# A change to a kernel

A Trainium2 kernel in raw Bass. Each change is traced through the code before it is run; then its result is given, and at the end why.

## The inputs

From the reference program:

~~~python
kernel_name = 'mk_perceiver_d1_seqx_r8_3b6902'
~~~

The reference program's inputs, by name, type and shape:

~~~text
x: float32 [4, 128, 128]
ctx_1024: float32 [4, 2048, 128]
mask_BxSxS2_bk0: bool [4, 128, 2048]
L0_xattn_Wq: float32 [128, 128]
L0_xattn_bq: float32 [128]
L0_xattn_Wk: float32 [128, 128]
L0_xattn_bk: float32 [128]
L0_xattn_Wv: float32 [128, 128]
L0_xattn_bv: float32 [128]
L0_xattn_Wo: float32 [128, 128]
L0_xattn_bo: float32 [128]
L0_ffn_gate_W: float32 [128, 8]
L0_ffn_mlp_W1: float32 [4, 128, 512]
L0_ffn_mlp_b1: float32 [4, 512]
L0_ffn_mlp_W2: float32 [4, 512, 128]
L0_ffn_mlp_b2: float32 [4, 128]
L0_ffn_kan_ln_g0: float32 [4, 128]
L0_ffn_kan_ln_b0: float32 [4, 128]
L0_ffn_kan_sl_W0: float32 [4, 1024, 256]
L0_ffn_kan_sl_b0: float32 [4, 256]
L0_ffn_kan_ln_g1: float32 [4, 256]
L0_ffn_kan_ln_b1: float32 [4, 256]
L0_ffn_kan_sl_W1: float32 [4, 2048, 128]
L0_ffn_kan_sl_b1: float32 [4, 128]
~~~

## The kernel

This version passes the check below. Parts that the changes do not touch are left out, as marked.

~~~python
from contextlib import ExitStack
import concourse.bass as bass
from concourse import mybir
import numpy as np
F32 = mybir.dt.float32
I32 = mybir.dt.int32
U32 = mybir.dt.uint32
U8 = mybir.dt.uint8
ALU = mybir.AluOpType
ACT = mybir.ActivationFunctionType
AX = mybir.AxisListType.X
P = 128
B = 4
H = 8
HD = 16
VW = 32
KEYS = 2048
TILES = KEYS // P
TAIL = 4
HEAD = TILES - TAIL
CREDIT = 1
SBUFS = 3
EPS = 1e-5
NEG = 1e30
NORMS = 4
GROUPS = ((0, 0, 4), (1, 0, 3), (1, 3, 4), (2, 0, 2), (2, 2, 4), (3, 0, 2), (3, 2, 4))
EX = 8
E2 = 4
G = 8
GRID = np.linspace(-1.2, 0.2, G).astype(np.float32)
F = 512
F2 = 256
SLOTS = 160
ROUNDS = 4
ROWS = SLOTS * ROUNDS
REST = SLOTS - P
ZP = 120
BQ, BK, G0, B0, SB0, G1, B1, SB1, MB2, MB1, NV = 0, 1, 2, 6, 10, 18, 26, 34, 38, 42, 58
C_ID, C_U, C_PM, C_IOTA, C_EOFF, C_LT, C_POW, NC = 0, 128, 256, 264, 264 + SLOTS, 272 + SLOTS, 336 + SLOTS, 353 + SLOTS
def layer(nc, x, ctxT, mask, Wqkv, Wo, rows2, gateW, KW0, KW1, MW1, MW2, vecs, consts, out):
    y_table = nc.dram_tensor("y_table", [EX * ROWS, P], F32, kind="Internal").ap()
    with ExitStack() as ctx:
        def sb(name, shape, dt=F32):
            return ctx.enter_context(nc.sbuf_tensor(name, shape, dt))
        def sem(name):
            return ctx.enter_context(nc.semaphore(name))
        cst = sb("cst", [P, NC])
        vec = sb("vec", [P, NV])
        hvec = sb("hvec", [P, 32])
        wqkv = sb("wqkv", [P, 3, P])
        wq, wk, wv = (wqkv[:, i] for i in range(3))
        bq2 = sb("bq2", [P, 2])
        wo = sb("wo", [P, P])
        rows = sb("rows", [P, 2, P])
        gate = sb("gate", [P, EX])
        kw0 = sb("kw0", [P, E2, G, F2])
# ... lines 57 to 64 left out
        xs = sb("xs", [P, B, P])
        xb = sb("xb", [P, B, P])
        xn = sb("xn", [P, B, P])
# ... lines 68 to 77 left out
        flags = sb("flags", [P, B, TILES])
# ... lines 79 to 84 left out
        mxb = sb("mxb", [P, B, H])
# ... lines 86 to 116 left out
        ARENA = 31440
        arena = sb("arena", [P, ARENA])
        at = [0]
        def part(size, pattern=None, **kw):
            a = arena[:, at[0]:at[0] + size]
            at[0] += size
            return a.rearrange(pattern, **kw) if pattern else a
        S = part(SBUFS * H * TAIL * P, "p (u h k) -> p u h k", u=SBUFS, h=H)
        PT = part(2 * H * P, "p (u n) -> p u n", u=2)
        V = part(B * TAIL * H * VW, "p (b t h w) -> p b t h w", b=B, t=TAIL, h=H)
        QM = part(2 * B * P, "p (r b q) -> p r b q", r=2, b=B)
        kT = part(B * TAIL * P, "p (b n) -> p b n", b=B)
        ctx_t = part(B * TAIL * P, "p (b n) -> p b n", b=B)
        mask_f = part(B * KEYS // 4)
        mbias = part(B * TAIL * P, "p (b k) -> p b k", b=B)
# ... lines 132 to 138 left out
        xnT = PT[:, 0, 0:B * P]
        mask_u8 = mask_f.bitcast(U8).rearrange("p (b k) -> p b k", b=B)
        mask_i32 = mask_f.bitcast(I32).rearrange("p (b t w) -> p b t w", b=B, w=P // 4)
# ... lines 142 to 169 left out
        ident = cst[:, C_ID:C_ID + P]
        upper = cst[:, C_U:C_U + P]
        parity = cst[:, C_PM:C_PM + 2]
# ... lines 173 to 176 left out
        AA = ctx.enter_context(nc.psum_tensor("A", [P, 2048], F32))
        A = [AA[:, 0:1024], AA[:, 1024:2048]]
        BANK = [AA[:, j * 512:(j + 1) * 512] for j in range(4)]
        C = [ctx.enter_context(nc.psum_tensor(f"C{i}", [P, 512], F32)) for i in range(2)]
        D = [ctx.enter_context(nc.psum_tensor(f"D{i}", [P, 512], F32)) for i in range(2)]
        OV = D
        KV = [C, D]
        X = [C[0], C[1]]
        Z = [A[0][:, 0:512], A[0][:, 512:1024]]
        HID = [[a[:, 0:512], a[:, 512:1024]] for a in A]
        MEAN = A[1][:, 0:512]
        VAR = A[1][0:E2, 512:512 + SLOTS]
        Y = [d[:, 0:SLOTS + 1] for d in D]
        YN = X
        x_in = sem("x_in")
        cst_in = sem("cst_in")
        wqkv_in = sem("wqkv_in")
        vec_in = sem("vec_in")
        mask_in = sem("mask_in")
        mask_head_in = sem("mask_head_in")
# ... lines 197 to 210 left out
        xn_made = sem("xn_made")
        xnT_made = sem("xnT_made")
        xnT_kept = sem("xnT_kept")
        qT_made = sem("qT_made")
        bq_made = sem("bq_made")
        qm_first = sem("qm_first")
        qm_last = sem("qm_last")
        kv_made = sem("kv_made")
        kv_kept = sem("kv_kept")
        flags_made = sem("flags_made")
        anyq_made = sem("anyq_made")
        word_made = sem("word_made")
        bias_made = sem("bias_made")
        xb_made = sem("xb_made")
        scores_made = sem("scores_made")
        scores_kept = sem("scores_kept")
        batch_max = sem("batch_max")
        shifted = sem("shifted")
# ... lines 229 to 306 left out
        STORED = (EX - 1) * 32
        FAR = float(1 << 20)
        def last_round_stored(eng, r):
            eng.wait_ge(y_stored, r * STORED)
            eng.wait_ge(y_stored_last, r * 32)
        def tanh_bias(g):
            return float(-0.5 * GRID[g])
        block = ctx.enter_context(nc.Block())
        def tile_no(b, t):
            return b * TAIL + t
        LAST = (B - 1) * TAIL
        def kv_before(seq):
            return CREDIT + HEAD * (seq if seq < B else 2 * seq - B)
        def load_flags(eng):
            eng.wait_ge(word_made, 1)
            word = eng.value_load(word_i[0:1, 0:1])
            return [word & (1 << k) for k in range(B * TAIL)], word & (1 << (B * TAIL))
        def rows_kept(r, n):
            return (yn_kept_mlp if n < E2 else yn_kept_kan), r * E2 + n % E2 + 1
        def when(eng, flag, body, passed_over):
            with eng.If(flag > 0):
                body()
            with eng.Else():
                eng.drain()
                for s, n in passed_over:
                    eng.sem_inc(s, n)
        @block.sync
        def _(sp):
            sp.dma_start(xs[:], x).then_inc(x_in, 16)
            sp.dma_start(ctx_t[:, 0], ctxT[0, :, HEAD * P:]).then_inc(ctx_in[0], 16)
            sp.dma_start(cst[:], consts).then_inc(cst_in, 16)
            sp.dma_start(mask_u8[:, :, HEAD * P:], mask[:, :, HEAD * P:]).then_inc(mask_in, 16)
            sp.dma_start(mask_u8[:, :, 0:HEAD * P], mask[:, :, 0:HEAD * P]).then_inc(mask_head_in, 16)
            for b in range(1, B):
                sp.dma_start(ctx_t[:, b], ctxT[b, :, HEAD * P:]).then_inc(ctx_in[b], 16)
            sp.dma_start(gate[:], gateW).then_inc(ffn_in, 16)
            sp.dma_start(kw0[:], KW0).then_inc(ffn_in, 16)
            sp.dma_start(mw1[:], MW1).then_inc(ffn_in, 16)
            sp.dma_start(mw2[:], MW2).then_inc(ffn_in, 16)
            sp.wait_ge(ones_made, 4)
            for e in range(EX):
                sp.dma_start(y_table[e * ROWS + SLOTS:(e + 1) * ROWS, :].rearrange("(p r) w -> p r w", p=ZP),
                             zeros[0:ZP, 0:P].unsqueeze(1).broadcast_to([ZP, (ROWS - SLOTS) // ZP, P])).then_inc(rows_cleared, 16)
            tail, head = load_flags(sp)
            def stream(first):
                for seq in range(first, first + B):
                    with sp.Fori(0, HEAD) as i:
                        sp.wait_ge(h_kv, CREDIT + i + HEAD * seq)
                        sp.wait_ge(h_biased, CREDIT + i + HEAD * seq)
                        sp.dma_start(h_ctx, ctxT[seq % B, :, bass.ds(i * P, P)]).then_inc(h_in, 16)
                        sp.dma_start(h_mask_u8, mask[:, seq % B, bass.ds(i * P, P)]).then_inc(h_in, 16)
                sp.wait_ge(h_in, 32 * HEAD * (first + B))
            for first in (0, B):
                when(sp, head, lambda: stream(first), [(h_in, 32 * HEAD * B)])
            sp.wait_ge(o_tok, B)
            sp.dma_start(kw1, KW1).then_inc(kw1_in, 16)
            def store_round(off, row):
                for n in range(EX):
                    e = n
                    stored = y_stored if n < EX - 1 else y_stored_last
                    sp.wait_ge(*rows_kept(off, n))
                    sp.dma_start(y_table[bass.ds(row + e * ROWS, P), :], yn[:, n, 0]).then_inc(stored, 16)
                    sp.dma_start(y_table[bass.ds(row + e * ROWS + P, REST), :], yn[0:REST, n, 1]).then_inc(stored, 16)
            store_round(0, 0)
            sp.wait_ge(rows_cleared, 16 * EX)
            sp.wait_ge(over_made, 1)
            over = sp.value_load(over_i[0:1, 0:1])
            with sp.If(over > 0):
                with sp.Fori(1, ROUNDS) as r:
                    store_round(r, r * SLOTS)
            for i in range(B):
                sp.wait_ge(fin_made, i + 1)
                sp.dma_start(out[:, i], fin[:, i]).then_inc(out_done, 16)
            sp.wait_ge(out_done, 16 * B)
        @block.gpsimd
        def _(pool):
# ... lines 383 to 387 left out
            def rstd_step(j):
                n, lo, hi = GROUPS[j]
                pool.wait_ge(var_ready, j + 1)
                nc.gpsimd.tensor_scalar(vare[:, n, lo:hi], mv[:, n, lo:hi, 1], EPS, None, ALU.add).then_inc(eps_added, 1)
                pool.wait_ge(eps_added, j + 1)
                nc.gpsimd.tensor_tensor(rstd[:, n, lo:hi], vare[:, n, lo:hi], mhalf[:, lo:hi], ALU.pow).then_inc(rstd_made, 1)
            pool.wait_ge(ones_made, 2)
            rstd_step(0)
            pool.wait_ge(row_w_cleared, 1)
            nc.gpsimd.memset(row_w[:].rearrange("p a b -> p (a b)")[:, 0::E2 + 1], 1.0 / F2).then_inc(row_w_made, 1)
            pool.wait_ge(mask_in, 16)
            for b in range(B):
                nc.gpsimd.tensor_scalar(mbias[:, b], mask_u8[:, b, HEAD * P:], NEG, -NEG, ALU.mult, ALU.add).then_inc(bias_made, 1)
                if b == 1:
                    for v in (V.rearrange("p b t h w -> p (b t h) w"), h_V):
                        nc.gpsimd.memset(v[:, :, HD + 1:], 0.0).then_inc(pads_made, 1)
                        nc.gpsimd.memset(v[:, :, HD:HD + 1], 1.0).then_inc(pads_made, 1)
            pool.wait_ge(flags_made, 1)
            pool.wait_ge(bias_made, B)
            nc.gpsimd.memset(oT[:, 2:], 0.0).then_inc(oT_cleared, 1)
            for b in range(B):
                if b == 0:
                    pool.wait_ge(batch_max, 1)
                for h in range(H):
                    if h % 2 == 0:
                        pool.wait_ge(scores_kept, 4 * b + h // 2 + 1)
                    s = S[:, b % SBUFS, h]
                    nc.gpsimd.tensor_scalar(s, s, mxb[:, b, h:h + 1], None, ALU.subtract).then_inc(shifted, 1)
            pool.wait_ge(wo_in, 32)
            for b in range(B):
                nc.gpsimd.tensor_tensor(xb[:, b], xs[:, b], rows[:, 1], ALU.add).then_inc(xb_made, 1)
            for j in (1, 2):
                rstd_step(j)
            pool.wait_ge(x1_made, 2)
            for t in range(B - 1):
                pool.wait_ge(term_made, 2 * t + 2)
                if t:
                    pool.wait_ge(x2_last, t)
                nc.gpsimd.tensor_tensor(x2[:, 2:4], (x2 if t else x1)[:, 2:4], prod[:, 2 * t:2 * t + 2], ALU.add).then_inc(x2_last, 1)
            for j in range(3, len(GROUPS)):
                rstd_step(j)
# ... lines 429 to 446 left out
        def _(act):
            for s in (h_kvkept, h_Tkept):
                act.sem_inc(s, CREDIT)
            act.dma_start(wqkv[:], Wqkv).then_inc(wqkv_in, 16)
            act.dma_start(vec[:], vecs).then_inc(vec_in, 16)
            act.dma_start(wo[:], Wo).then_inc(wo_in, 16)
            act.dma_start(rows[:], rows2.partition_broadcast(P)).then_inc(wo_in, 16)
            act.wait_ge(vec_in, 16)
            def keep_keys_values(b):
                act.wait_ge(kv_made, b + 1)
                act.activation(kT[:, b], KV[b % 2][0][:, :], ACT.Identity, bias=vec[:, BK:BK + 1], scale=1.0
                               ).then_inc(kv_kept, 1)
                act.activation(V[:, b, :, :, 0:HD], KV[b % 2][1][:, :].rearrange("p (t h w) -> p t h w", t=TAIL, h=H),
                               ACT.Copy).then_inc(kv_kept, 1)
            keep_keys_values(0)
            act.wait_ge(xnT_made, 1)
            act.activation(xnT, D[0][:, :], ACT.Copy).then_inc(xnT_kept, 1)
            act.wait_ge(bq_made, 1)
            act.wait_ge(qT_made, 1)
            for p in range(2):
                act.activation(QM[:, p, 0:2], BANK[0][:, 0:2 * P].rearrange("p (b q) -> p b q", b=2), ACT.Identity,
                               bias=bq2[:, p:p + 1], scale=parity[:, p:p + 1]).then_inc(qm_first, 1)
            keep_keys_values(1)
            tail, head = load_flags(act)
            def stream(sums):
                for b in range(B):
                    seq = b + B * sums
                    with act.Fori(0, HEAD) as i:
                        act.wait_ge(h_kv, CREDIT + i + HEAD * seq + 1)
                        act.wait_ge(h_scores, CREDIT + i + HEAD * seq)
                        act.activation(h_kT, C[0][:, 0:P], ACT.Identity, bias=vec[:, BK:BK + 1], scale=1.0
                                       ).then_inc(h_kvkept, 1)
                        if sums:
                            act.wait_ge(h_mixed, CREDIT + i + HEAD * b)
                            act.activation(h_V[:, :, 0:HD], C[0][:, P:2 * P].rearrange("p (h w) -> p h w", h=H), ACT.Copy
                                           ).then_inc(h_kvkept, 1)
                            act.wait_ge(h_vec, CREDIT + i + HEAD * seq + 1)
                            act.activation(h_S, h_S, ACT.Exp).then_inc(h_probs, 1)
                            for g in range(2):
                                act.wait_ge(h_T, CREDIT + i * 2 + 2 * HEAD * b + g + 1)
                                act.activation(h_PT[:, g * 512:(g + 1) * 512], C[g][:, :], ACT.Copy).then_inc(h_Tkept, 1)
            def exponentials(k):
                def body():
                    if k >= 2:
                        act.wait_ge(mixed, k - 1)
                    for g in range(2):
                        act.wait_ge(probsT_made, 2 * k + g + 1)
                        act.activation(PT[:, k % 2, g * 512:(g + 1) * 512], C[g][:, :], ACT.Exp).then_inc(probsT_kept, 1)
                when(act, tail[k], body, [(probsT_kept, 2)])
            when(act, head, lambda: stream(False), [(h_kvkept, HEAD * B)])
            keep_keys_values(2)
            keep_keys_values(3)
            for k in range(B * TAIL):
                if k == LAST:
                    when(act, head, lambda: stream(True), [(h_kvkept, 2 * HEAD * B), (h_probs, HEAD * B), (h_Tkept, 2 * HEAD * B)])
                exponentials(k)
            act.wait_ge(onT_made, 1)
            act.activation(onT[:, 0:(B - 1) * P], C[0][:, 0:(B - 1) * P], ACT.Copy).then_inc(onT_kept, 1)
            act.wait_ge(onT_made, 2)
            act.activation(onT[:, (B - 1) * P:], A[0][:, 0:P], ACT.Copy).then_inc(onT_kept, 1)
            for s in range(B):
                act.wait_ge(xn1_made, s + 1)
# ... lines 509 to 549 left out
                def rows_out(n):
                    act.wait_ge(yn_made, r * EX + n + 1)
                    act.activation(yn[:, n, 0], YN[n % 2][:, 0:P], ACT.Copy)
                    act.activation(yn[0:REST, n, 1], YN[n % 2][0:REST, P:2 * P], ACT.Copy).then_inc(yn_kept_kan, 1)
# ... lines 554 to 573 left out
        def _(pe):
# ... lines 575 to 577 left out
            def keys_values(b):
                pe.wait_ge(ctx_in[b], 16)
                if b >= 2:
                    pe.wait_ge(kv_kept, 2 * (b - 1))
                k, v = KV[b % 2]
                mm(k[:, :], wk[:], ctx_t[:, b], start=True, stop=True)
                for t in range(TAIL):
                    last = mm(v[:, t * P:(t + 1) * P], ctx_t[:, b, t * P:(t + 1) * P], wv[:], start=True, stop=True)
                last.then_inc(kv_made, 1)
            pe.wait_ge(wqkv_in, 16)
            keys_values(0)
            pe.wait_ge(cst_in, 16)
            for b in range(B):
                pe.wait_ge(xn_made, b + 1)
                last = nc.tensor.transpose(D[0][:, b * P:(b + 1) * P], xn[:, b], ident)
            last.then_inc(xnT_made, 1)
            pe.wait_ge(xnT_kept, 1)
            for i in range(2):
                mm(BANK[2 * i][:, 0:2 * P], wq[:], xnT[:, 2 * i * P:2 * (i + 1) * P], start=True, stop=True).then_inc(qT_made, 1)
            def scores(b, u):
                if b == 0:
                    pe.wait_ge(qm_first, 2)
                    pe.wait_ge(kv_kept, 1)
                    if u == 1:
                        pe.wait_ge(qm_last, 2)
                elif u == 0:
                    pe.wait_ge(kv_kept, 2 * b + 1)
                if 4 * b + u >= 2:
                    pe.wait_ge(scores_kept, 4 * b + u - 1)
                for j in range(u % 2 * 2, u % 2 * 2 + 2):
                    last = mm(BANK[j], QM[32 * j:32 * j + 32, u // 2, b], kT[32 * j:32 * j + 32, b], start=True, stop=True)
                last.then_inc(scores_made, 1)
            scores(0, 0)
            scores(0, 1)
            pe.wait_ge(ones_made, 4)
            pe.wait_ge(flags_made, 1)
            mm(D[1][0:1, 0:B * TILES], ones[:, 0:1], flags[:].rearrange("p b t -> p (b t)"), start=True, stop=True
               ).then_inc(anyq_made, 1)
            scores(0, 2)
            scores(0, 3)
            pe.wait_ge(word_made, 1)
            keys_values(1)
            tail, head = load_flags(pe)
            def open_sums(b):
                mm(OV[b % 2][:, 0:256], zeros16[:, 0:P], zeros16[:, 0:256], start=True, stop=True, skip_group_check=True
                   ).then_inc(ov_zeroed, 1)
            def mix_heads(b, v, probsT):
                for h in range(H):
                    last = mm(OV[b % 2][VW * (h % 4):VW * (h % 4 + 1), (h // 4) * P:(h // 4 + 1) * P], v[:, h],
                              probsT[:, h * P:(h + 1) * P], start=False, stop=True, skip_group_check=True)
                return last
            def stream(sums):
                pe.wait_ge(kv_kept, 2 * B if sums else 4)
                pe.wait_ge(scores_kept, 4 * B if sums else 4)
                for b in range(B):
                    seq = b + B * sums
                    if sums:
                        if b:
                            pe.wait_ge(h_added, b)
                        open_sums(1)
                    with pe.Fori(0, HEAD) as i:
                        pe.wait_ge(h_in, i * 32 + 32 * (HEAD * seq + 1))
                        pe.wait_ge(h_kvkept, kv_before(seq) + i * (1 + sums))
                        if sums:
                            pe.wait_ge(h_Tkept, CREDIT + i * 2 + 2 * HEAD * b)
                            mm(C[0][:, 0:P], wk[:], h_ctx, start=True, stop=True)
                            mm(C[0][:, P:2 * P], h_ctx, wv[:], start=True, stop=True).then_inc(h_kv, 1)
                        else:
                            mm(C[0][:, 0:P], wk[:], h_ctx, start=True, stop=True).then_inc(h_kv, 1)
                        pe.wait_ge(h_kvkept, kv_before(seq) + i * (1 + sums) + 1 + sums)
                        pe.wait_ge(h_kept, CREDIT + i + HEAD * seq)
                        for h in range(H):
                            j = h % 4
                            last = mm(BANK[j][:, h // 4 * P:(h // 4 + 1) * P], QM[32 * j:32 * j + 32, h // 4, b], h_kT[32 * j:32 * j + 32],
                                      start=True, stop=True)
                        last.then_inc(h_scores, 1)
                        if sums:
                            pe.wait_ge(h_probs, i + HEAD * b + 1)
                            for g in range(2):
                                for j in range(4):
                                    last = nc.tensor.transpose(C[g][:, j * P:(j + 1) * P], h_S[:, 4 * g + j], ident)
                                last.then_inc(h_T, 1)
                            pe.wait_ge(h_Tkept, CREDIT + i * 2 + 2 * HEAD * b + 2)
                            mix_heads(1, h_V, h_PT).then_inc(h_mixed, 1)
                pe.wait_ge(h_kept, CREDIT + HEAD * B * (1 + sums))
            def transposes(k):
                b, t = divmod(k, TAIL)
                def body():
                    for g in range(2):
                        pe.wait_ge(shifted, H * b + 4 * g + 4)
                        if k:
                            pe.wait_ge(probsT_kept, 2 * k + g - 1)
                        for j in range(4):
                            last = nc.tensor.transpose(C[g][:, j * P:(j + 1) * P], S[:, b % SBUFS, 4 * g + j, t * P:(t + 1) * P], ident)
                        last.then_inc(probsT_made, 1)
                when(pe, tail[k], body, [(probsT_made, 2)])
            def mix(k):
                b, t = divmod(k, TAIL)
                if t == 0:
                    if b >= 2:
                        pe.wait_ge(oT_kept, b - 1)
                    if b == B - 1:
                        pe.wait_ge(h_added, B)
                    open_sums(b)
                def body():
                    pe.wait_ge(probsT_kept, 2 * k + 2)
                    mix_heads(b, V[:, b, t], PT[:, k % 2]).then_inc(mixed, 1)
                when(pe, tail[k], body, [(mixed, 1)])
            when(pe, head, lambda: stream(False), [(h_kv, HEAD * B), (h_scores, HEAD * B)])
            scores(1, 0)
            scores(1, 1)
            keys_values(2)
            scores(1, 2)
            keys_values(3)
            scores(1, 3)
            pe.wait_ge(kv_kept, 2 * B)
            pe.wait_ge(pads_made, 4)
            def to_queries(b):
                pe.wait_ge(oT_kept, b + 1)
                for g in range(2):
                    n = 2 * b + g
                    last = nc.tensor.transpose(A[1][:, n * P:(n + 1) * P], oT[:, b, g * P:(g + 1) * P], ident)
                last.then_inc(o_tok, 1)
            for k in range(B * TAIL):
                b, t = divmod(k, TAIL)
                if b + 2 < B:
                    scores(b + 2, t)
                if t == 0 and k:
                    mix(k - 1)
                if k == LAST:
                    pe.wait_ge(scores_kept, 4 * B)
                    pe.wait_ge(oT_kept, 2)
                    when(pe, head, lambda: stream(True),
                         [(h_kv, HEAD * B), (h_scores, HEAD * B), (h_T, 2 * HEAD * B), (h_mixed, HEAD * B)])
                    pe.wait_ge(h_added, B)
                    to_queries(0)
                    to_queries(1)
                transposes(k)
                if t:
                    mix(k - 1)
                if k == LAST + 2:
                    to_queries(2)
            mix(B * TAIL - 1)
            pe.wait_ge(on_made, B - 1)
            pe.wait_ge(probsT_kept, 2 * B * TAIL)
            for b in range(B - 1):
                last = nc.tensor.transpose(C[0][:, b * P:(b + 1) * P], on[:, b * P:(b + 1) * P], ident)
# ... lines 725 to 776 left out
                def means(n):
                    pe.wait_ge(z_kept, r * E2 + n + 1)
                    if n:
                        pe.wait_ge(zd_made, r * E2 + n)
                    for c in range(2):
                        last = mm(MEAN[:, 0:SLOTS], mean_w[:], zs[:, n, c], start=(c == 0), stop=(c == 1))
                    last.then_inc(mean_made, 1)
                def variances(n):
                    pe.wait_ge(zq_made, r * E2 + n + 1)
                    for c in range(2):
                        last = mm(VAR, row_w[:, n], zq[:, n, c], start=(n == 0 and c == 0), stop=(n == E2 - 1 and c == 1))
                    if n == E2 - 1:
                        last.then_inc(vars_made, 1)
                def spread(n):
                    if n == 0:
                        pe.wait_ge(inverse_made, r + 1)
                        pe.wait_ge(xe_kept, r * EX + EX)
                    if n >= 2:
                        pe.wait_ge(scaled, r * E2 + n - 1)
                    mm(X[n % 2][:, 0:SLOTS], spread_w[:, n], rsd, start=True, stop=True).then_inc(spread_made, 1)
# ... lines 797 to 807 left out
                def down(m):
                    if m >= 2:
                        pe.wait_ge(yT_kept, r * EX + m - 1)
                    for c in range(4):
                        pe.wait_ge(hid_kept, r * 16 + 4 * m + c + 1)
                        last = mm(Y[m % 2][:, 0:SLOTS], mw2[:, m, c], hT[:, m, c], start=(c == 0), stop=(c == 3))
                    last.then_inc(y_made, 1)
# ... lines 815 to 872 left out
        def _(dve):
# ... lines 874 to 877 left out
            def own(ins):
                count[0] += 1
                ins.then_inc(dv, 1)
            def own_done():
                dve.wait_ge(dv, count[0])
            def statistics(j, src):
                n, lo, hi = GROUPS[j]
                for b in range(lo, hi):
                    own(v.bn_stats(stats[:, n, b], src[:, b]))
                first = count[0] - (hi - lo)
                for b in range(lo, hi):
                    dve.wait_ge(dv, first + b - lo + 1)
                    i = v.bn_aggr(mv[:, n, b], stats[:, n, b])
                    if b < hi - 1:
                        own(i)
                    else:
                        i.then_inc(var_ready, 1)
            def normed(j, src, dst, made, blocks=None):
                n, lo, hi = GROUPS[j]
                own_done()
                dve.wait_ge(var_ready, j + 1)
                dve.wait_ge(rstd_made, j + 1)
                for b in (blocks or range(lo, hi)):
                    v.tensor_scalar(dst[:, b], src[:, b], mv[:, n, b, 0:1], rstd[:, n, b:b + 1], ALU.subtract, ALU.mult
                                    ).then_inc(made, 1)
            own(v.memset(mxh[:], -NEG))
            dve.wait_ge(x_in, 16)
            statistics(0, xs)
            normed(0, xs, xn, xn_made)
            dve.wait_ge(vec_in, 16)
            dve.wait_ge(cst_in, 16)
            v.tensor_scalar(bq2[:], parity, vec[:, BQ:BQ + 1], None, ALU.mult).then_inc(bq_made, 1)
            dve.wait_ge(mask_in, 16)
            own(v.tensor_reduce(flags[:, :, HEAD:], mask_i32[:, :, HEAD:], AX, ALU.max))
            dve.wait_ge(bq_made, 1)
            dve.wait_ge(qT_made, 2)
            for p in range(2):
                v.tensor_scalar(QM[:, p, 2:4], BANK[2][:, 0:2 * P].rearrange("p (b q) -> p b q", b=2), parity[:, p:p + 1], bq2[:, p:p + 1],
                                ALU.mult, ALU.add).then_inc(qm_last, 1)
            dve.wait_ge(mask_head_in, 16)
            own(v.tensor_reduce(flags[:, :, 0:HEAD], mask_i32[:, :, 0:HEAD], AX, ALU.max))
            own_done()
            v.tensor_scalar(flags[:], flags[:], 0.0, None, ALU.is_gt).then_inc(flags_made, 1)
            def keep_scores(b, u):
                dve.wait_ge(scores_made, 4 * b + u + 1)
                if u == 0:
                    dve.wait_ge(bias_made, b + 1)
                    if b >= SBUFS:
                        dve.wait_ge(probsT_made, 2 * TAIL * (b - SBUFS + 1))
                        dve.wait_ge(shifted, H * (b - SBUFS + 1))
                for h in (2 * u, 2 * u + 1):
                    start, top = (mxh[:, b, h:h + 1], mxb[:, b, h:h + 1]) if b else (-NEG, mx0[:, h:h + 1])
                    last = v.tensor_tensor_reduce(S[:, b % SBUFS, h], BANK[h % 4], mbias[:, b], 1.0, start, ALU.add, ALU.max, top)
                last.then_inc(scores_kept, 1)
            keep_scores(0, 0)
            keep_scores(0, 1)
            dve.wait_ge(anyq_made, 1)
            anyq = D[1][0:1, 0:B * TILES].rearrange("p (b t) -> p b t", b=B)
            own(v.tensor_copy(anyf[:, 0:B * TAIL].rearrange("p (b t) -> p b t", b=B), anyq[:, :, HEAD:]))
            own(v.tensor_reduce(anyf[:, B * TAIL:], anyq[:, :, 0:HEAD], mybir.AxisListType.XY, ALU.max))
# ... lines 938 to 940 left out
            own(v.tensor_reduce(word_f[:], anyf[:], AX, ALU.add))
            own_done()
            v.tensor_copy(word_i[:], word_f[:]).then_inc(word_made, 1)
            keep_scores(0, 2)
            keep_scores(0, 3)
            tail, head = load_flags(dve)
            def spread(ap, n):
                return ap.unsqueeze(2).broadcast_to([P, H, n])
            def stream(sums):
                for b in range(B):
                    seq = b + B * sums
                    with dve.Fori(0, HEAD) as i:
                        dve.wait_ge(h_in, i * 32 + 32 * (HEAD * seq + 1))
                        dve.wait_ge(h_vec, CREDIT + i + HEAD * seq)
                        v.tensor_scalar(h_bias, h_mask_u8, NEG, -NEG, ALU.mult, ALU.add).then_inc(h_biased, 1)
                        dve.wait_ge(h_scores, CREDIT + i + HEAD * seq + 1)
                        dve.wait_ge(h_biased, CREDIT + i + HEAD * seq + 1)
                        if sums:
                            dve.wait_ge(h_T, CREDIT + i * 2 + 2 * HEAD * b)
                        v.tensor_tensor(h_S.rearrange("p (r j) k -> p j r k", r=2),
                                        AA[:, :].rearrange("p (j r k) -> p j r k", j=4, k=P)[:, :, 0:2],
                                        h_bias.unsqueeze(1).unsqueeze(1).broadcast_to([P, 4, 2, P]), ALU.add).then_inc(h_kept, 1)
                        dve.wait_ge(h_kept, CREDIT + i + HEAD * seq + 1)
                        if sums:
                            v.tensor_tensor(h_S, h_S, spread(mxb[:, b], P), ALU.subtract).then_inc(h_vec, 1)
                        else:
                            v.tensor_reduce(mxt[:], h_S, AX, ALU.max).then_inc(h_max, 1)
                            dve.wait_ge(h_max, i + HEAD * b + 1)
                            v.tensor_tensor(mxh[:, b], mxh[:, b], mxt[:], ALU.max).then_inc(h_vec, 1)
                    if sums:
                        dve.wait_ge(h_mixed, CREDIT + HEAD * (b + 1))
                        v.tensor_tensor(oT[:, b], oT[:, b], OV[1][:, 0:256], ALU.add).then_inc(h_added, 1)
            def keep_sums(b):
                dve.wait_ge(ov_zeroed, b + 1)
                dve.wait_ge(mixed, TAIL * (b + 1))
                if b < 2:
                    dve.wait_ge(bias_made, B)
                    v.tensor_copy(oT[:, b], OV[b % 2][:, 0:256]).then_inc(oT_kept, 1)
                else:
                    dve.wait_ge(h_added, B)
                    v.tensor_tensor(oT[:, b], oT[:, b], OV[b % 2][:, 0:256], ALU.add).then_inc(oT_kept, 1)
            when(dve, head, lambda: stream(False),
                 [(h_biased, HEAD * B), (h_kept, HEAD * B), (h_vec, HEAD * B), (h_max, HEAD * B)])
            dve.wait_ge(scores_kept, 4)
            dve.wait_ge(h_vec, CREDIT + HEAD * B)
            v.tensor_tensor(mxb[:, 0], mx0[:], mxh[:, 0], ALU.max).then_inc(batch_max, 1)
            for b in range(1, B):
                for u in range(4):
                    keep_scores(b, u)
                if b >= 2:
                    keep_sums(b - 2)
            own(v.tensor_reduce(notwipe[:], flags[:], AX, ALU.max))
            v.tensor_copy(spread_w[:], ident[0:E2, 0:E2].unsqueeze(2).broadcast_to([E2, E2, P])).then_inc(spread_w_made, 1)
            own(v.tensor_scalar(hvec[:, 0:8], vec[:, G0:G0 + 8], 0.5, None, ALU.mult))
            own(v.tensor_scalar(hvec[:, 8:24], vec[:, G1:G1 + 16], 0.5, None, ALU.mult))
# ... lines 996 to 999 left out
            keep_sums(2)
            def reciprocals(lo, hi):
                dve.wait_ge(o_tok, hi)
                otok = A[1][:, lo * 256:hi * 256]
                own(v.tensor_scalar(den[:, lo:hi], otok.rearrange("p (b h w) -> p b h w", h=H, w=VW)[:, :, :, HD], 0.5, None, ALU.max))
                own_done()
                own(v.reciprocal(rden[:, lo:hi], den[:, lo:hi]))
            def divide(lo, hi):
                otok = A[1][:, lo * 256:hi * 256]
                own_done()
                own(v.tensor_tensor(rdw[:, lo:hi], rden[:, lo:hi], notwipe[:, lo:hi].unsqueeze(2).broadcast_to([P, hi - lo, H]), ALU.mult))
                own_done()
                own(v.tensor_tensor(on[:, lo * P:hi * P].rearrange("p (n w) -> p n w", w=HD),
                                    otok.rearrange("p (n w) -> p n w", w=VW)[:, :, 0:HD],
                                    rdw[:, lo:hi].rearrange("p b h -> p (b h)").unsqueeze(2).broadcast_to([P, (hi - lo) * H, HD]), ALU.mult))
            def skip_wiped(lo, hi):
                dve.wait_ge(wo_in, 32)
                own_done()
                for b in range(lo, hi):
                    v.scalar_tensor_tensor(on[:, b * P:(b + 1) * P], rows[:, 0], notwipe[:, b:b + 1], on[:, b * P:(b + 1) * P],
                                           ALU.mult, ALU.add).then_inc(on_made, 1)
            dve.wait_ge(shifted, H * B)
            reciprocals(0, B - 1)
            divide(0, B - 1)
            skip_wiped(0, B - 1)
# ... lines 1025 to 1140 left out
                def step(ins):
                    mine[0] += 1
                    ins.then_inc(fv, 1)
                def step_done(back=0):
                    dve.wait_ge(fv, off + (mine[0] - back))
# ... lines 1146 to 1149 left out
                def choose(n):
                    e = E2 + n if n < E2 else n - E2
                    if n >= 4:
                        dve.wait_ge(gathered, r * EX + n - 3)
                    for i in range(B):
                        v.tensor_scalar(onehot[:, n % 4, i], iota1, posm[:, i, e:e + 1], None, ALU.is_equal
                                        ).then_inc(onehot_made, 1)
# ... lines 1157 to 1164 left out
                def squares0(n, gs=(0, 4)):
                    for g in gs:
                        dve.wait_ge(t0_made, r * 8 + 2 * n + g // 4 + 1)
                        if n >= 2 and g == 0:
                            dve.wait_ge(z_made, r * E2 + n - 1)
                        t = T0[:, n % 2, g:g + 4]
                        v.tensor_tensor(SQ0[:, n % 2, g:g + 4, 0:SLOTS], t, t, ALU.mult).then_inc(sq0_made, 1)
# ... lines 1172 to 1178 left out
                def centre(n):
                    dve.wait_ge(mean_made, r * E2 + n + 1)
                    v.tensor_tensor(zd[:, n], zs[:, n], MEAN[:, 0:SLOTS].unsqueeze(1).broadcast_to([P, 2, SLOTS]), ALU.subtract
                                    ).then_inc(zd_made, 1)
                    dve.wait_ge(zd_made, r * E2 + n + 1)
                    v.tensor_tensor(zq[:, n], zd[:, n], zd[:, n], ALU.mult).then_inc(zq_made, 1)
                def keep_vars():
                    dve.wait_ge(vars_made, r + 1)
                    v.tensor_scalar(var, VAR, EPS, None, ALU.add).then_inc(vars_kept, 1)
                def invert():
                    dve.wait_ge(std_made, r + 1)
                    v.reciprocal(rsd, var).then_inc(inverse_made, 1)
                def scale(n):
                    dve.wait_ge(spread_made, r * E2 + n + 1)
                    v.tensor_tensor(zq[:, n], zd[:, n], X[n % 2][:, 0:SLOTS].unsqueeze(1).broadcast_to([P, 2, SLOTS]), ALU.mult
                                    ).then_inc(scaled, 1)
# ... lines 1195 to 1227 left out
                def rows_out(n):
                    dve.wait_ge(yn_made, r * EX + n + 1)
                    v.tensor_copy(yn[:, n, 0], YN[n % 2][:, 0:P])
                    v.tensor_copy(yn[0:REST, n, 1], YN[n % 2][0:REST, P:2 * P]).then_inc(yn_kept_mlp, 1)
# ... lines 1232 to 1311 left out
    def a(name):
        return np.asarray(i[name])
# ... lines 1314 to 1332 left out
def build(nc, arrays):
    args = []
    for name, value in arrays.items():
        args.append(nc.dram_tensor(name, value.shape, mybir.dt.from_np(value.dtype), kind="ExternalInput").ap())
    out = nc.dram_tensor("out", (B, P, P), F32, kind="ExternalOutput").ap()
    args[2] = args[2].bitcast(U8) if args[2].dtype != U8 else args[2]
    layer(nc, *args, out.rearrange("b q d -> q b d"))
# ... lines 1340 to 1348 left out
~~~

## The check

Each version is built for the chip and then run in the instruction-level simulator with its race detector on. The run must end, and the outputs must be finite and agree with the reference within bounds. A version can fail by a data race, a semaphore race, a deadlock, NaN or inf, wrong values, a read of memory that it has not written, or a refusal by the build. The simulator fills memory that was never written with NaN and refuses most reads of bytes that still belong to an earlier tile.

## Change 1, to the kernel above

~~~diff
--- before.py
+++ after.py
@@ -36,7 +36,7 @@
 REST = SLOTS - P
 ZP = 120
 BQ, BK, G0, B0, SB0, G1, B1, SB1, MB2, MB1, NV = 0, 1, 2, 6, 10, 18, 26, 34, 38, 42, 58
-C_ID, C_U, C_PM, C_IOTA, C_EOFF, C_LT, C_POW, NC = 0, 128, 256, 264, 264 + SLOTS, 272 + SLOTS, 336 + SLOTS, 353 + SLOTS
+C_ID, C_PM, C_FIRST, C_U, C_IOTA, C_EOFF, C_LT, C_POW, NC = 0, 128, 136, 136, 264, 264 + SLOTS, 272 + SLOTS, 336 + SLOTS, 353 + SLOTS
 def layer(nc, x, ctxT, mask, Wqkv, Wo, rows2, gateW, KW0, KW1, MW1, MW2, vecs, consts, out):
     y_table = nc.dram_tensor("y_table", [EX * ROWS, P], F32, kind="Internal").ap()
     with ExitStack() as ctx:
@@ -50,6 +50,7 @@
         wqkv = sb("wqkv", [P, 3, P])
         wq, wk, wv = (wqkv[:, i] for i in range(3))
         bq2 = sb("bq2", [P, 2])
+        warm = sb("warm", [P, 1])
         wo = sb("wo", [P, P])
         rows = sb("rows", [P, 2, P])
         gate = sb("gate", [P, EX])
@@ -189,6 +190,7 @@
         Y = [d[:, 0:SLOTS + 1] for d in D]
         YN = X
         x_in = sem("x_in")
+        ident_in = sem("ident_in")
         cst_in = sem("cst_in")
         wqkv_in = sem("wqkv_in")
         vec_in = sem("vec_in")
@@ -213,6 +215,7 @@
         xnT_kept = sem("xnT_kept")
         qT_made = sem("qT_made")
         bq_made = sem("bq_made")
+        qT_first = sem("qT_first")
         qm_first = sem("qm_first")
         qm_last = sem("qm_last")
         kv_made = sem("kv_made")
@@ -334,8 +337,9 @@
         def _(sp):
             sp.dma_start(xs[:], x).then_inc(x_in, 16)
             sp.dma_start(ctx_t[:, 0], ctxT[0, :, HEAD * P:]).then_inc(ctx_in[0], 16)
-            sp.dma_start(cst[:], consts).then_inc(cst_in, 16)
+            sp.dma_start(cst[:, 0:C_FIRST], consts[:, 0:C_FIRST]).then_inc(ident_in, 16)
             sp.dma_start(mask_u8[:, :, HEAD * P:], mask[:, :, HEAD * P:]).then_inc(mask_in, 16)
+            sp.dma_start(cst[:, C_FIRST:], consts[:, C_FIRST:]).then_inc(cst_in, 16)
             sp.dma_start(mask_u8[:, :, 0:HEAD * P], mask[:, :, 0:HEAD * P]).then_inc(mask_head_in, 16)
             for b in range(1, B):
                 sp.dma_start(ctx_t[:, b], ctxT[b, :, HEAD * P:]).then_inc(ctx_in[b], 16)
@@ -405,14 +409,6 @@
             pool.wait_ge(flags_made, 1)
             pool.wait_ge(bias_made, B)
             nc.gpsimd.memset(oT[:, 2:], 0.0).then_inc(oT_cleared, 1)
-            for b in range(B):
-                if b == 0:
-                    pool.wait_ge(batch_max, 1)
-                for h in range(H):
-                    if h % 2 == 0:
-                        pool.wait_ge(scores_kept, 4 * b + h // 2 + 1)
-                    s = S[:, b % SBUFS, h]
-                    nc.gpsimd.tensor_scalar(s, s, mxb[:, b, h:h + 1], None, ALU.subtract).then_inc(shifted, 1)
             pool.wait_ge(wo_in, 32)
             for b in range(B):
                 nc.gpsimd.tensor_tensor(xb[:, b], xs[:, b], rows[:, 1], ALU.add).then_inc(xb_made, 1)
@@ -452,21 +448,22 @@
             act.dma_start(wo[:], Wo).then_inc(wo_in, 16)
             act.dma_start(rows[:], rows2.partition_broadcast(P)).then_inc(wo_in, 16)
             act.wait_ge(vec_in, 16)
+            act.activation(warm[:], vec[:, 0:1], ACT.Exp)
             def keep_keys_values(b):
-                act.wait_ge(kv_made, b + 1)
+                act.wait_ge(kv_made, 2 * b + 1)
                 act.activation(kT[:, b], KV[b % 2][0][:, :], ACT.Identity, bias=vec[:, BK:BK + 1], scale=1.0
                                ).then_inc(kv_kept, 1)
+                act.wait_ge(kv_made, 2 * b + 2)
                 act.activation(V[:, b, :, :, 0:HD], KV[b % 2][1][:, :].rearrange("p (t h w) -> p t h w", t=TAIL, h=H),
                                ACT.Copy).then_inc(kv_kept, 1)
             keep_keys_values(0)
-            act.wait_ge(xnT_made, 1)
-            act.activation(xnT, D[0][:, :], ACT.Copy).then_inc(xnT_kept, 1)
             act.wait_ge(bq_made, 1)
-            act.wait_ge(qT_made, 1)
+            act.wait_ge(qT_first, 1)
             for p in range(2):
-                act.activation(QM[:, p, 0:2], BANK[0][:, 0:2 * P].rearrange("p (b q) -> p b q", b=2), ACT.Identity,
-                               bias=bq2[:, p:p + 1], scale=parity[:, p:p + 1]).then_inc(qm_first, 1)
+                act.activation(QM[:, p, 0], D[1][:, 0:P], ACT.Identity, bias=bq2[:, p:p + 1], scale=parity[:, p:p + 1]
+                               ).then_inc(qm_first, 1)
             keep_keys_values(1)
+            keep_keys_values(2)
             tail, head = load_flags(act)
             def stream(sums):
                 for b in range(B):
@@ -494,7 +491,6 @@
                         act.activation(PT[:, k % 2, g * 512:(g + 1) * 512], C[g][:, :], ACT.Exp).then_inc(probsT_kept, 1)
                 when(act, tail[k], body, [(probsT_kept, 2)])
             when(act, head, lambda: stream(False), [(h_kvkept, HEAD * B)])
-            keep_keys_values(2)
             keep_keys_values(3)
             for k in range(B * TAIL):
                 if k == LAST:
@@ -579,44 +575,47 @@
                 pe.wait_ge(ctx_in[b], 16)
                 if b >= 2:
                     pe.wait_ge(kv_kept, 2 * (b - 1))
+                if b == 3:
+                    pe.wait_ge(word_made, 1)
                 k, v = KV[b % 2]
-                mm(k[:, :], wk[:], ctx_t[:, b], start=True, stop=True)
+                mm(k[:, :], wk[:], ctx_t[:, b], start=True, stop=True).then_inc(kv_made, 1)
                 for t in range(TAIL):
                     last = mm(v[:, t * P:(t + 1) * P], ctx_t[:, b, t * P:(t + 1) * P], wv[:], start=True, stop=True)
                 last.then_inc(kv_made, 1)
             pe.wait_ge(wqkv_in, 16)
             keys_values(0)
-            pe.wait_ge(cst_in, 16)
+            pe.wait_ge(ident_in, 16)
             for b in range(B):
                 pe.wait_ge(xn_made, b + 1)
-                last = nc.tensor.transpose(D[0][:, b * P:(b + 1) * P], xn[:, b], ident)
-            last.then_inc(xnT_made, 1)
-            pe.wait_ge(xnT_kept, 1)
-            for i in range(2):
-                mm(BANK[2 * i][:, 0:2 * P], wq[:], xnT[:, 2 * i * P:2 * (i + 1) * P], start=True, stop=True).then_inc(qT_made, 1)
+                nc.tensor.transpose(D[0][:, b * P:(b + 1) * P] if b else BANK[0][:, 0:P], xn[:, b], ident).then_inc(xnT_made, 1)
+                if b == 1:
+                    pe.wait_ge(xnT_kept, 1)
+                    mm(D[1][:, 0:P], wq[:], xnT[:, 0:P], start=True, stop=True).then_inc(qT_first, 1)
+            pe.wait_ge(xnT_kept, 2)
+            mm(D[0][:, P:B * P], wq[:], xnT[:, P:B * P], start=True, stop=True).then_inc(qT_made, 1)
             def scores(b, u):
+                if 2 * b + u:
+                    pe.wait_ge(scores_kept, 2 * b + u)
                 if b == 0:
-                    pe.wait_ge(qm_first, 2)
-                    pe.wait_ge(kv_kept, 1)
-                    if u == 1:
-                        pe.wait_ge(qm_last, 2)
-                elif u == 0:
-                    pe.wait_ge(kv_kept, 2 * b + 1)
-                if 4 * b + u >= 2:
-                    pe.wait_ge(scores_kept, 4 * b + u - 1)
-                for j in range(u % 2 * 2, u % 2 * 2 + 2):
-                    last = mm(BANK[j], QM[32 * j:32 * j + 32, u // 2, b], kT[32 * j:32 * j + 32, b], start=True, stop=True)
+                    pe.wait_ge(qm_first, u + 1)
+                if b == 1 and u == 0:
+                    pe.wait_ge(qm_last, 2)
+                pe.wait_ge(kv_kept, 2 * b + 1)
+                for j in range(4):
+                    last = mm(BANK[j], QM[32 * j:32 * j + 32, u, b], kT[32 * j:32 * j + 32, b], start=True, stop=True)
                 last.then_inc(scores_made, 1)
             scores(0, 0)
+            pe.wait_ge(qm_last, 2)
+            pe.wait_ge(qm_first, 2)
+            keys_values(1)
             scores(0, 1)
             pe.wait_ge(ones_made, 4)
             pe.wait_ge(flags_made, 1)
+            pe.wait_ge(kv_kept, 4)
             mm(D[1][0:1, 0:B * TILES], ones[:, 0:1], flags[:].rearrange("p b t -> p (b t)"), start=True, stop=True
                ).then_inc(anyq_made, 1)
-            scores(0, 2)
-            scores(0, 3)
+            keys_values(2)
             pe.wait_ge(word_made, 1)
-            keys_values(1)
             tail, head = load_flags(pe)
             def open_sums(b):
                 mm(OV[b % 2][:, 0:256], zeros16[:, 0:P], zeros16[:, 0:256], start=True, stop=True, skip_group_check=True
@@ -627,8 +626,8 @@
                               probsT[:, h * P:(h + 1) * P], start=False, stop=True, skip_group_check=True)
                 return last
             def stream(sums):
-                pe.wait_ge(kv_kept, 2 * B if sums else 4)
-                pe.wait_ge(scores_kept, 4 * B if sums else 4)
+                pe.wait_ge(kv_kept, 2 * B if sums else 6)
+                pe.wait_ge(scores_kept, 2 * B if sums else 2)
                 for b in range(B):
                     seq = b + B * sums
                     if sums:
@@ -664,7 +663,7 @@
                 b, t = divmod(k, TAIL)
                 def body():
                     for g in range(2):
-                        pe.wait_ge(shifted, H * b + 4 * g + 4)
+                        pe.wait_ge(shifted, 2 * b + g + 1)
                         if k:
                             pe.wait_ge(probsT_kept, 2 * k + g - 1)
                         for j in range(4):
@@ -685,11 +684,8 @@
                 when(pe, tail[k], body, [(mixed, 1)])
             when(pe, head, lambda: stream(False), [(h_kv, HEAD * B), (h_scores, HEAD * B)])
             scores(1, 0)
+            keys_values(3)
             scores(1, 1)
-            keys_values(2)
-            scores(1, 2)
-            keys_values(3)
-            scores(1, 3)
             pe.wait_ge(kv_kept, 2 * B)
             pe.wait_ge(pads_made, 4)
             def to_queries(b):
@@ -700,12 +696,10 @@
                 last.then_inc(o_tok, 1)
             for k in range(B * TAIL):
                 b, t = divmod(k, TAIL)
-                if b + 2 < B:
-                    scores(b + 2, t)
                 if t == 0 and k:
                     mix(k - 1)
                 if k == LAST:
-                    pe.wait_ge(scores_kept, 4 * B)
+                    pe.wait_ge(scores_kept, 2 * B)
                     pe.wait_ge(oT_kept, 2)
                     when(pe, head, lambda: stream(True),
                          [(h_kv, HEAD * B), (h_scores, HEAD * B), (h_T, 2 * HEAD * B), (h_mixed, HEAD * B)])
@@ -713,6 +707,8 @@
                     to_queries(0)
                     to_queries(1)
                 transposes(k)
+                if b + 2 < B and t % 2 == 0:
+                    scores(b + 2, t // 2)
                 if t:
                     mix(k - 1)
                 if k == LAST + 2:
@@ -903,34 +899,48 @@
             own(v.memset(mxh[:], -NEG))
             dve.wait_ge(x_in, 16)
             statistics(0, xs)
-            normed(0, xs, xn, xn_made)
+            def keep_xnT(n, lo, hi):
+                dve.wait_ge(xnT_made, hi)
+                v.tensor_copy(xnT[:, lo * P:hi * P], (D[0] if lo else BANK[0])[:, lo * P:hi * P]).then_inc(xnT_kept, 1)
+            normed(0, xs, xn, xn_made, (0, 1))
+            keep_xnT(0, 0, 1)
+            normed(0, xs, xn, xn_made, (2, 3))
             dve.wait_ge(vec_in, 16)
-            dve.wait_ge(cst_in, 16)
+            dve.wait_ge(ident_in, 16)
             v.tensor_scalar(bq2[:], parity, vec[:, BQ:BQ + 1], None, ALU.mult).then_inc(bq_made, 1)
+            keep_xnT(1, 1, B)
             dve.wait_ge(mask_in, 16)
             own(v.tensor_reduce(flags[:, :, HEAD:], mask_i32[:, :, HEAD:], AX, ALU.max))
             dve.wait_ge(bq_made, 1)
-            dve.wait_ge(qT_made, 2)
+            dve.wait_ge(qT_made, 1)
+            dve.wait_ge(qT_made, 1)
             for p in range(2):
-                v.tensor_scalar(QM[:, p, 2:4], BANK[2][:, 0:2 * P].rearrange("p (b q) -> p b q", b=2), parity[:, p:p + 1], bq2[:, p:p + 1],
+                v.tensor_scalar(QM[:, p, 1:B], D[0][:, P:B * P].rearrange("p (b q) -> p b q", b=B - 1), parity[:, p:p + 1], bq2[:, p:p + 1],
                                 ALU.mult, ALU.add).then_inc(qm_last, 1)
-            dve.wait_ge(mask_head_in, 16)
-            own(v.tensor_reduce(flags[:, :, 0:HEAD], mask_i32[:, :, 0:HEAD], AX, ALU.max))
-            own_done()
-            v.tensor_scalar(flags[:], flags[:], 0.0, None, ALU.is_gt).then_inc(flags_made, 1)
             def keep_scores(b, u):
-                dve.wait_ge(scores_made, 4 * b + u + 1)
+                dve.wait_ge(scores_made, 2 * b + u + 1)
                 if u == 0:
                     dve.wait_ge(bias_made, b + 1)
                     if b >= SBUFS:
                         dve.wait_ge(probsT_made, 2 * TAIL * (b - SBUFS + 1))
-                        dve.wait_ge(shifted, H * (b - SBUFS + 1))
-                for h in (2 * u, 2 * u + 1):
+                        dve.wait_ge(shifted, 2 * (b - SBUFS + 1))
+                for j in range(4):
+                    h = 4 * u + j
                     start, top = (mxh[:, b, h:h + 1], mxb[:, b, h:h + 1]) if b else (-NEG, mx0[:, h:h + 1])
-                    last = v.tensor_tensor_reduce(S[:, b % SBUFS, h], BANK[h % 4], mbias[:, b], 1.0, start, ALU.add, ALU.max, top)
+                    last = v.tensor_tensor_reduce(S[:, b % SBUFS, h], BANK[j], mbias[:, b], 1.0, start, ALU.add, ALU.max, top)
                 last.then_inc(scores_kept, 1)
+            def shift(b, u):
+                dve.wait_ge(scores_kept, 2 * b + u + 1)
+                for h in range(4 * u, 4 * u + 4):
+                    last = v.tensor_scalar(S[:, b % SBUFS, h], S[:, b % SBUFS, h], mxb[:, b, h:h + 1], None, ALU.subtract)
+                last.then_inc(shifted, 1)
             keep_scores(0, 0)
+            dve.wait_ge(mask_head_in, 16)
+            own(v.tensor_reduce(flags[:, :, 0:HEAD], mask_i32[:, :, 0:HEAD], AX, ALU.max))
+            own_done()
+            v.tensor_scalar(flags[:], flags[:], 0.0, None, ALU.is_gt).then_inc(flags_made, 1)
             keep_scores(0, 1)
+            dve.wait_ge(cst_in, 16)
             dve.wait_ge(anyq_made, 1)
             anyq = D[1][0:1, 0:B * TILES].rearrange("p (b t) -> p b t", b=B)
             own(v.tensor_copy(anyf[:, 0:B * TAIL].rearrange("p (b t) -> p b t", b=B), anyq[:, :, HEAD:]))
@@ -941,8 +951,6 @@
             own(v.tensor_reduce(word_f[:], anyf[:], AX, ALU.add))
             own_done()
             v.tensor_copy(word_i[:], word_f[:]).then_inc(word_made, 1)
-            keep_scores(0, 2)
-            keep_scores(0, 3)
             tail, head = load_flags(dve)
             def spread(ap, n):
                 return ap.unsqueeze(2).broadcast_to([P, H, n])
@@ -981,14 +989,18 @@
                     v.tensor_tensor(oT[:, b], oT[:, b], OV[b % 2][:, 0:256], ALU.add).then_inc(oT_kept, 1)
             when(dve, head, lambda: stream(False),
                  [(h_biased, HEAD * B), (h_kept, HEAD * B), (h_vec, HEAD * B), (h_max, HEAD * B)])
-            dve.wait_ge(scores_kept, 4)
+            dve.wait_ge(scores_kept, 2)
             dve.wait_ge(h_vec, CREDIT + HEAD * B)
             v.tensor_tensor(mxb[:, 0], mx0[:], mxh[:, 0], ALU.max).then_inc(batch_max, 1)
+            dve.wait_ge(batch_max, 1)
+            shift(0, 0)
+            shift(0, 1)
             for b in range(1, B):
-                for u in range(4):
+                for u in range(2):
                     keep_scores(b, u)
-                if b >= 2:
-                    keep_sums(b - 2)
+                    shift(b, u)
+                    if b == B - 1:
+                        keep_sums(u)
             own(v.tensor_reduce(notwipe[:], flags[:], AX, ALU.max))
             v.tensor_copy(spread_w[:], ident[0:E2, 0:E2].unsqueeze(2).broadcast_to([E2, E2, P])).then_inc(spread_w_made, 1)
             own(v.tensor_scalar(hvec[:, 0:8], vec[:, G0:G0 + 8], 0.5, None, ALU.mult))
@@ -1018,7 +1030,7 @@
                 for b in range(lo, hi):
                     v.scalar_tensor_tensor(on[:, b * P:(b + 1) * P], rows[:, 0], notwipe[:, b:b + 1], on[:, b * P:(b + 1) * P],
                                            ALU.mult, ALU.add).then_inc(on_made, 1)
-            dve.wait_ge(shifted, H * B)
+            dve.wait_ge(shifted, 2 * B)
             reciprocals(0, B - 1)
             divide(0, B - 1)
             skip_wiped(0, B - 1)
~~~

### Trace

1. The hunks, in order.
 - Constants: `C_PM` moves to 128, `C_FIRST` = `C_U` = 136. New names: `warm` [P,1], semaphores `ident_in`, `qT_first`.
 - sync: the `cst` load splits at column 136.
 - gpsimd: the shift loop goes, with its waits on `batch_max` and `scores_kept`.
 - scalar: a warm Exp; `kv_made` counts two per batch; the `xnT` copy goes; QM batch 0 comes from D[1]; `keep_keys_values(2)` moves before the flags.
 - tensor: transposes into BANK[0] and D[0]; queries into D[1] and D[0]; `scores` does four heads at a time; key/value products are reordered.
 - `stream` and `transposes` thresholds change; loop scores follow transposes.
 - vector: `keep_xnT`, QM 1..3, four-head `keep_scores`, new `shift`, `keep_sums` moved into batch 3.

2. Constants. Widths stay: identity 0–127, parity slot 128–135, upper 136–263, iota from 264. The two DMAs write disjoint columns 0–135 and 136 on. `constants` is partly left out, so its use of the names cannot be read. Are later columns read before `cst_in`? Vector waits `cst_in` before `anyq_made`, hence before `word_made`. Tensor and scalar load the flags after `word_made`, so their later reads are ordered. Vector and tensor wait `ident_in` for identity and parity; scalar's parity read follows `bq_made`, issued after vector's `ident_in` wait.

3. `warm` reads `vec[:, 0:1]` after `act.wait_ge(vec_in, 16)` and nobody reads its result. Scalar may write SBUF. Growth is four bytes before any padding, and the total cannot be formed here.

4. Query front end. Vector norms blocks 0 and 1 (`xn_made` 2), then waits `xnT_made` 1. Can tensor deliver that? It needs `wqkv_in`, `ctx_in[0]`, `ident_in`, `xn_made` 1: yes. Transpose 0 goes to BANK[0]; vector copies and gives `xnT_kept` 1. Transpose 1 goes to D[0][128:256], then after `xnT_kept` 1 the product goes to D[1] with `qT_first`. Vector's BANK[0] read touches neither D bank. Blocks 2 and 3 are normed after that copy, so transposes 2 and 3 proceed and `xnT_made` reaches 4. Vector copies D[0] columns 128–511, `xnT_kept` 2; only then does tensor overwrite D[0] and give `qT_made` 1. No collision and no cycle.

5. QM. Scalar writes `QM[:, p, 0]` from D[1] after `bq_made` and `qT_first`. Vector writes `QM[:, p, 1:B]` as [P,3,128] from 384 columns of D[0], after `qT_made` 1. The duplicated `qT_made` wait is harmless. All four batches in both parities are covered. `keys_values(1)` overwrites D[0] and D[1] only after `qm_last` 2 and `qm_first` 2, so both readers are finished.

6. First scores. `scores(0,0)` waits `qm_first` 1 and `kv_kept` 1 and writes banks 0–3 from `QM[...,0,0]`. BANK[0]'s earlier reader finished before `xnT_kept` 1. `scores(0,1)` waits `scores_kept` 1 and `qm_first` 2. Head mapping h = 4u + j gives bank j and parity u, matching old bank h%4 and parity h//4. The count comes from the fourth matmul; the Trainium skill (TensorE) states that matmuls complete in program order.

7. Does the flag chain cycle? Vector: `keep_scores(0,0)`, flags, `keep_scores(0,1)`, `anyq_made`. Tensor: `scores(0,1)` after `scores_kept` 1, then `flags_made`, `kv_kept` 4, anyq. Gpsimd gives all `bias_made` before its own `flags_made` wait. Scalar reaches `kv_kept` 4 from batches 0 and 1 with no flag wait. The anyq write to D[1] follows scalar's V read through that 4. It closes.

8. Key/value counts. Batch b gives `kv_made` 2b+1 after keys and 2b+2 after values; scalar waits on exactly these. Keys and values are separate banks, so reading the first while the second is written does not collide. `keys_values(2)` reuses C after `kv_kept` 2. `keys_values(3)` reuses D after `kv_kept` 4 and `word_made`, the latter covering vector's anyq read. Scalar keeps batch 2 before `word_made`; tensor issues it before that wait too.

9. Optional head stream. It starts after `kv_kept` 6, so C's batch-2 values are read, and after `scores_kept` 2. All QM is complete from step 5. It ends on `h_kept`, so `scores(1,0)` cannot overwrite unread banks. `stream(True)` waits 8 and 8. The full definitions of the `h_` buffers are left out, so aliasing with batch 2's kT cannot be checked there.

10. `shift`. Vector waits `scores_kept` 2b+u+1, covering S and `mxb` of heads 4u..4u+3; ScalarE and VectorE queues are strict FIFO according to the Trainium skill, so the last-op increment covers the four. For batch 0, `batch_max` 1 is waited. Each later head gets its `mxb` from one reduction seeded by `mxh`, so its maximum is final when shifted. `shifted` totals 8. `transposes` wait 2b+g+1, group g being heads 4g..4g+3: k=0 needs 1 and 2; k=12 needs 7 and 8. `reciprocals` waits 8. Counts agree.

11. Main loop, by hand. Before it, `scores(1,0)` and `scores(1,1)` lead to `scores_kept` 4 and `shifted` 4. k=0: transposes, then `scores(2,0)` needing `scores_kept` 4. k=2: `scores(2,1)` needing 5. k=4: `mix(3)` brings `mixed` to 4, transposes need `shifted` 3 and 4, then `scores(3,0)` needs 6. Vector's `keep_scores(3,0)` reuses S slot 0 after `probsT_made` 8, given by k=0..3. Can the early `keep_sums(0)` block? It needs `mixed` 4, given at the start of k=4, before `scores(3,0)` itself. `scores(3,1)` at k=6 needs `scores_kept` 7, already given before `keep_sums(0)`. `keep_sums(1)` needs `mixed` 8, from `mix(7)` at k=8, whose transposes (4..7) need only batch 1 shifts. `mix(8)` at k=9 needs `oT_kept` 1, and k=12 needs 2 and `scores_kept` 8. Scalar's PT reuse at k needs `mixed` k-1, always issued one trip earlier. No cycle.

12. Removed gpsimd waits. `xb` is now formed earlier; it reads `xs`, covered by `var_ready` 1 after vector's `x_in`, and `rows` by `wo_in` 32. The `oT` clear keeps `flags_made` and `bias_made`. The scores in S and `mxb` are no longer touched by gpsimd. All semaphores `shifted`, `xnT_kept`, `qT_first` have one incrementing engine, so no mixed counting arises.

13. Weighing. No printed line shows a fault. The riskiest new access is `keys_values(1)` overwriting D[0] and D[1] while two engines read queries there, closed by `pe.wait_ge(qm_last, 2)` and `pe.wait_ge(qm_first, 2)`. Next is `keep_sums(0)` inside batch 3, closed by `mix(3)` preceding `scores(3,0)`. The remaining risk lies in the omitted buffer layout and constants. The forecast is a pass.

Verdict before the run: it passes the check (chance of passing: 87 in 100).

### Result

The version passed the check. It also gave the right result on a Trainium2 chip.

## Why change 1 passed

A near version failed with a data race:

~~~text
PsumBankConflict: PSUM bank conflict (core 0): PE WRITE(D1) and the earlier Activation READ(D1) both use PSUM bank 7, partitions 0-31, and nothing orders them: the earlier instruction is Activation instruction #9 and engine PE is only synchronized with Activation instructions through #8.
Prior Instruction I-555 : ACT Activation out=[dt.float32@arena_set+18944:[[31440, 128], [1, 128]]] in=[dt.float32@D1_set:[[512, 128], [1, 128]], dt.float32@bq2_set+1:[[2, 128], [1, 1]], dt.float32@cst_set+129:[[513, 128], [1, 1]], 0] func=ActivationFunctionType.Identity  update:S[qm_first]++1
[cut]
~~~

From that version to this one:

~~~diff
--- before.py
+++ after.py
@@ -464,4 +464,5 @@
                                ).then_inc(qm_first, 1)
             keep_keys_values(1)
+            keep_keys_values(2)
             tail, head = load_flags(act)
             def stream(sums):
@@ -491,5 +492,4 @@
                 when(act, tail[k], body, [(probsT_kept, 2)])
             when(act, head, lambda: stream(False), [(h_kvkept, HEAD * B)])
-            keep_keys_values(2)
             keep_keys_values(3)
             for k in range(B * TAIL):
@@ -607,5 +607,5 @@
             scores(0, 0)
             pe.wait_ge(qm_last, 2)
-            pe.wait_ge(xnT_kept, 2)
+            pe.wait_ge(qm_first, 2)
             keys_values(1)
             scores(0, 1)
~~~

The easiest place to break is `keys_values(1)`. It writes D[0] and D[1], and for b = 1 its guard `if b >= 2:` gives no `kv_kept` wait. Batch 0's queries sit in D[1], and scalar reads them twice, for p = 0 and p = 1, each raising `qm_first` by one. Just before, `scores(0, 0)` has `pe.wait_ge(qm_first, u + 1)`, which is 1 and covers p = 0, not p = 1. The line that keeps it right is `pe.wait_ge(qm_first, 2)` ahead of `keys_values(1)`; `pe.wait_ge(qm_last, 2)` covers vector's reads of D[0].

The near version had `pe.wait_ge(xnT_kept, 2)` in that place. That is a vector count, already waited on before the second query product, so it orders nothing on scalar. The message's earlier instruction reads D1 with bias `bq2_set+1` and scale `cst_set+129`, which is p = 1 with `C_PM` = 128. Tensor was synchronised only through #8, likely the p = 0 read. The cut message does not print the tensor write; likely it is the value product of `keys_values(1)` into D[1].

The rule is in the message and in the Trainium skill's PSUM page: two engines on one bank and quadrant need an ordering. On the chip the near version is not run.

The trace in hindsight. The forecast was right. Step 5 decided it: it names `qm_last` 2 and `qm_first` 2 as what holds `keys_values(1)` back, and step 13 ranks that overwrite first, which is the pair the near version's message shows. Recounted: `qm_first` reaches 2, `scores(0, 0)` waits for 1, `shifted` ends at 8, `scores_kept` at 8, `mixed` is 4 after `mix(3)`, and the constant width 513 agrees with the message. 

Steps 2 and 9 rested on left-out lines, `constants` and the `h_` buffers. The pass and the right result on the chip settle these for the inputs that were run; the printed text does not say whether the head stream was taken.

To carry over. When a change puts a new operand into a PSUM bank that a later matmul reuses, count every read of it on each reading engine and check that the overwriting engine waits for the last one. A wait that an earlier consumer needed may cover only the first read.
